# A change to a kernel

A Trainium2 kernel in Tile. Each change is traced through the code before it is run; then its result is given, and at the end why.

## The inputs

From the reference program:

~~~python
kernel_name = 'mk_adj_seq_d2_adj_256_48dfc1'
~~~

The reference program's inputs, by name, type and shape:

~~~text
x: float32 [64, 256, 256]
adj: int32 [64, 256, 256]
L0_gnn_W1: float32 [256, 256]
L0_gnn_a1: float32 [512, 1]
L0_gnn_W2: float32 [256, 256]
L0_gnn_a2: float32 [512, 1]
L0_gnn_w_ff1: float32 [256, 1024]
L0_gnn_b_ff1: float32 [1024]
L0_gnn_w_ff2: float32 [1024, 256]
L0_gnn_b_ff2: float32 [256]
L0_gnn_g_ln1: float32 [256]
L0_gnn_b_ln1: float32 [256]
L0_gnn_g_ln2: float32 [256]
L0_gnn_b_ln2: float32 [256]
L1_gnn_Wq: float32 [256, 256]
L1_gnn_bq: float32 [256]
L1_gnn_Wk: float32 [256, 256]
L1_gnn_bk: float32 [256]
L1_gnn_Wv: float32 [4, 256, 256]
L1_gnn_bv: float32 [4, 256]
L1_gnn_Wo: float32 [256, 256]
L1_gnn_bo: float32 [256]
L1_gnn_W1: float32 [256, 1024]
L1_gnn_b1: float32 [1024]
L1_gnn_W2: float32 [1024, 256]
L1_gnn_b2: float32 [256]
L1_gnn_g1: float32 [256]
L1_gnn_beta1: float32 [256]
L1_gnn_g2: float32 [256]
L1_gnn_beta2: float32 [256]
~~~

## The kernel

This version passes the check below. Parts that the changes do not touch are left out, as marked.

~~~python
import math
from contextlib import ExitStack
import concourse.bass as bass
import concourse.tile as tile
from concourse import mybir
from concourse.masks import make_identity
from concourse._compat import with_exitstack
F32 = mybir.dt.float32
I32 = mybir.dt.int32
AF = mybir.ActivationFunctionType
ALU = mybir.AluOpType
AX = mybir.AxisListType
PSUM = bass.MemoryType.PSUM
P = 128
NEG = -9000000000000000.0
ALPHA = 0.2
EPS = 1e-05
@with_exitstack
def general_path(
    ctx: ExitStack,
    tc: tile.TileContext,
    x, adj,
# ... lines 23 to 26 left out
):
    nc = tc.nc
    B, N, F = x.shape
    FF = g_wf1.shape[1]
    NR = t_Wv.shape[0]
    H = 8
    DH = F // H
    KB = F // P
    FB = FF // P
    NB = N // P
    G = 2
    T = G * NB
    TN = G * N
    HPB = P // DH
    assert F == 256 and N == 256 and TN == 512 and DH == 32
    const = ctx.enter_context(tc.tile_pool(name="gconst", bufs=1))
    io = ctx.enter_context(tc.tile_pool(name="gio", bufs=2))
    work = ctx.enter_context(tc.tile_pool(name="gwork", bufs=2))
    psum = ctx.enter_context(tc.tile_pool(name="gpsum", bufs=1, space=PSUM))
    ctx.enter_context(nc.allow_non_contiguous_dma(reason="vectors, once"))
    def bank(name):
        return psum.tile([P, 512], F32, tag="g", name=name, bufs=3)
    def load(u):
        xs = io.tile([P, T, F], F32, tag="xs", name="gxs")
        nc.sync.dma_start(xs, x[bass.ds(u * G, G)].rearrange("b (c p) f -> p (b c) f", p=P))
        af = io.tile([P, T, N], F32, tag="af", name="gaf")
        nc.gpsimd.dma_start(af, adj[bass.ds(u * G, G)].rearrange("b (c p) f -> p (b c) f", p=P))
        return xs, af
    ident = const.tile([P, P], F32, name="ident")
    make_identity(nc, ident)
    neg = const.tile([P, 1], F32, name="neg")
    nc.vector.memset(neg, NEG)
    mhalf = const.tile([P, T], F32, name="mhalf")
    nc.vector.memset(mhalf, -0.5)
    def weight(w, name):
        t = const.tile([P, w.shape[0] // P, w.shape[1]], F32, name=name)
        nc.scalar.dma_start(t, w.rearrange("(c p) f -> p c f", p=P))
        return t
    def column(v, name):
        n = v.shape[0] // P
        t = const.tile([P, n], F32, name=name)
        nc.scalar.dma_start(t, v.rearrange("(c p) -> p c", p=P))
        return t
    def row(v, name):
        n = v.shape[0]
        t = const.tile([P, n], F32, name=name)
        nc.scalar.dma_start(t, bass.AP(tensor=v.tensor, offset=v.offset, ap=[[0, P], [1, n]]))
        return t
    def gat_weights(W, a, name):
        we = const.tile([P, KB, F + 1], F32, name=f"{name}we")
        nc.scalar.dma_start(we[:, :, :F], W.rearrange("(c p) f -> p c f", p=P))
        ac = column(a.rearrange("f o -> (f o)"), f"{name}a")
        ar = work.tile([P, 2 * KB, P], F32, tag="v", name=f"{name}ar", bufs=1)
        nc.vector.tensor_copy(ar, ac[:, :, None].to_broadcast([P, 2 * KB, P]))
        wt = work.tile([P, KB, F], F32, tag="h1", name=f"{name}wt", bufs=1)
# ... lines 82 to 86 left out
        wa = const.tile([P, KB, P], F32, name=f"{name}wa")
# ... lines 88 to 106 left out
    wv = const.tile([P, KB, NR, F], F32, name="wv")
# ... lines 108 to 117 left out
    def to_features(src, name, scale=None, shift=None):
        dst = work.tile([P, KB, TN], F32, tag="hT", name=name, bufs=3)
        for k in range(KB):
            ps = bank(f"{name}p{k}")
            for t in range(T):
                nc.tensor.transpose(ps[:, t * P:(t + 1) * P], src[:, t, k * P:(k + 1) * P], ident)
            if scale is None:
                nc.vector.tensor_copy(dst[:, k, :], ps)
            else:
                nc.vector.tensor_scalar(dst[:, k, :], ps, scale[:, k:k + 1], shift[:, k:k + 1],
                                        op0=ALU.mult, op1=ALU.add)
        return dst
    def adjacency(u, af):
        aT, off = [], []
        for b in range(G):
# ... lines 133 to 137 left out
            a = work.tile([P, NB * N], F32, tag="aT", name=f"aT{u}_{b}", bufs=4)
            nc.scalar.copy(a, ps)
            o = work.tile([P, NB * N], I32, tag="off", name=f"off{u}_{b}", bufs=2)
# ... lines 141 to 144 left out
    def gat_weighted(u, l, hT, weights, off):
# ... lines 146 to 150 left out
        wh = work.tile([P, T, F + 1], F32, tag="wh", name=f"wh{name}")
# ... lines 152 to 157 left out
        s = work.tile([P, T, N], F32, tag="s", name=f"s{name}")
# ... lines 159 to 162 left out
        nm = work.tile([P, T], F32, tag="nm", name=f"nm{name}")
        z = work.tile([P, T], F32, tag="z", name=f"z{name}")
        rz = work.tile([P, T], F32, tag="rz", name=f"rz{name}")
# ... lines 166 to 179 left out
    def add_blocks(u, name, y, res, b, lhs, rhs, n):
        ps = bank(f"{name}{u}_{b}")
        for i in range(NB):
            t = b * NB + i
            for k in range(n):
                nc.tensor.matmul(ps[:, i * F:(i + 1) * F], lhs(t, k), rhs(b, k),
                                 start=(k == 0), stop=(k == n - 1))
        bt = slice(b * NB, (b + 1) * NB)
        nc.vector.tensor_tensor(y[:, bt, :].rearrange("p t f -> p (t f)"), ps,
                                res[:, bt, :].rearrange("p t f -> p (t f)"), ALU.add)
    def normed(u, l, y):
        st = work.tile([P, T, 6], F32, tag="st", name=f"st{u}_{l}")
        mv = work.tile([P, T, 2], F32, tag="mv", name=f"mv{u}_{l}")
        ve = work.tile([P, T], F32, tag="ve", name=f"ve{u}_{l}")
        rs = work.tile([P, T], F32, tag="rs", name=f"rs{u}_{l}")
        for t in range(T):
            nc.vector.bn_stats(st[:, t, :], y[:, t, :])
            nc.vector.bn_aggr(mv[:, t, :], st[:, t, :])
        nc.vector.tensor_scalar(ve, mv[:, :, 1], EPS, None, op0=ALU.add)
        nc.gpsimd.tensor_tensor(rs, ve, mhalf, ALU.pow)
        for t in range(T):
            nc.vector.tensor_scalar(y[:, t, :], y[:, t, :], mv[:, t, 0:1], rs[:, t:t + 1],
                                    op0=ALU.subtract, op1=ALU.mult)
        return y
    def affine(u, l, xn, g, b):
        r = work.tile([P, T, F], F32, tag="res", name=f"res{u}_{l}")
        nc.gpsimd.tensor_mul(r, xn, g[:, None, :].to_broadcast([P, T, F]))
        nc.gpsimd.tensor_add(r, r, b[:, None, :].to_broadcast([P, T, F]))
        return r
    def feed_forward(u, l, hT, wi, bi, func, wo_, res):
        h1 = work.tile([P, FB, TN], F32, tag="h1", name=f"h1{u}_{l}", bufs=1)
# ... lines 211 to 216 left out
        y = work.tile([P, T, F], F32, tag="y", name=f"yf{u}_{l}")
# ... lines 218 to 221 left out
    def attention(u, hT, aT):
        qk = []
        for w, c, name in ((wq, bq, "q"), (wk, bk, "k")):
            d = work.tile([P, KB, TN], F32, tag=name, name=f"{name}{u}", bufs=1)
# ... lines 226 to 233 left out
        v = work.tile([P, T, NR * F], F32, tag="v", name=f"v{u}", bufs=1)
# ... lines 235 to 243 left out
        oT = work.tile([P, KB, TN], F32, tag="oT", name=f"oT{u}", bufs=1)
        isd = 1.0 / math.sqrt(DH)
        def weighted(b, h):
            m, a = divmod(h, HPB)
            hp = slice(a * DH, (a + 1) * DH)
            n = f"{u}_{b}_{h}"
            ps = psum.tile([P, NB, N], F32, tag="s", name=f"sp{n}", bufs=2)
            for i in range(NB):
                i0 = b * N + i * P
                nc.tensor.matmul(ps[:, i, :], q[hp, m, i0:i0 + P],
                                 k_[hp, m, b * N:(b + 1) * N], start=True, stop=True)
            nm = work.tile([P, 3, NB], F32, tag="hm", name=f"hm{n}", bufs=4)
            nc.vector.tensor_reduce(nm[:, 0, :], ps, AX.X, ALU.max)
            nc.vector.tensor_scalar(nm[:, 0, :], nm[:, 0, :], -isd, None, op0=ALU.mult)
            e = work.tile([P, NB, N], F32, tag="e", name=f"e{n}", bufs=3)
            for i in range(NB):
                nc.scalar.activation(e[:, i, :], ps[:, i, :], AF.Exp, bias=nm[:, 0, i:i + 1],
                                     scale=isd, accum_out=nm[:, 1, i:i + 1])
            nc.vector.reciprocal(nm[:, 2, :], nm[:, 1, :])
            nc.gpsimd.tensor_mul(e, e, nm[:, 2, :, None].to_broadcast([P, NB, N]))
            return e
        def applied(b, h, e, po):
            m, a = divmod(h, HPB)
            hp = slice(a * DH, (a + 1) * DH)
            n = f"{u}_{b}_{h}"
            pt = psum.tile([P, NB * N], F32, tag="pt", name=f"pt{n}", bufs=2)
            for j in range(NB):
                for i in range(NB):
                    nc.tensor.transpose(pt[:, j * N + i * P:j * N + (i + 1) * P],
                                        e[:, i, j * P:(j + 1) * P], ident)
            er = work.tile([P, NR, NB * N], F32, tag="er", name=f"er{n}", bufs=2)
            for r in range(NR):
                nc.vector.scalar_tensor_tensor(er[:, r, :], aT[b], float(r), pt,
                                               op0=ALU.is_equal, op1=ALU.mult)
            for r in range(NR):
                for j in range(NB):
                    nc.tensor.matmul(po[hp, m, :],
                                     v[:, b * NB + j, r * F + h * DH:r * F + (h + 1) * DH],
                                     er[:, r, j * N:(j + 1) * N],
                                     start=(r == 0 and j == 0),
                                     stop=(r == NR - 1 and j == NB - 1))
        heads = [(b, h) for b in range(G) for h in range(H)]
        ahead = [weighted(*heads[0]), weighted(*heads[1])]
        for n, (b, h) in enumerate(heads):
            if h == 0:
                po = psum.tile([P, KB, N], F32, tag="o", name=f"po{u}_{b}")
# ... lines 290 to 295 left out
    with tc.For_i(0, B // G, 1) as at:
# ... lines 297 to 301 left out
        hT = work.tile([P, KB, TN], F32, tag="hT", name=f"gT{u}", bufs=3)
# ... lines 303 to 311 left out
        y = work.tile([P, T, F], F32, tag="y", name=f"yg{u}")
# ... lines 313 to 324 left out
        y = work.tile([P, T, F], F32, tag="y", name=f"yo{u}")
# ... lines 326 to 336 left out
def narrow_path(
    ctx: ExitStack,
    tc: tile.TileContext,
    x, adj,
# ... lines 341 to 344 left out
):
    nc = tc.nc
    B, N, F = x.shape
    FF = g_wf1.shape[1]
    H = 8
    DH = F // H
    KB = F // P
    FB = FF // P
    NB = N // P
    G = 2
    T = G * NB
    TN = G * N
    NG = B // G
    HPB = P // DH
    WX = F + 4
    WH = F + 2
    assert F == 256 and N == 256 and TN == 512 and DH == 32
    const = ctx.enter_context(tc.tile_pool(name="const", bufs=1))
    io = ctx.enter_context(tc.tile_pool(name="io", bufs=2))
    work = ctx.enter_context(tc.tile_pool(name="work", bufs=2))
    psum = ctx.enter_context(tc.tile_pool(name="psum", bufs=1, space=PSUM))
    ctx.enter_context(nc.allow_non_contiguous_dma(reason="vectors, once"))
    def bank(name):
        return psum.tile([P, 512], F32, tag="g", name=name, bufs=6)
    Q = P // 32
    def load_x(u):
        xq = io.tile([P, KB, TN], F32, tag="xq", name=f"xq{u}", bufs=1)
        xu = x[G * u:G * (u + 1)].rearrange("b (n r) (k q c) -> q k r (b n) c", r=32, k=KB, c=32)
        for q in range(Q):
            for k in range(KB):
                nc.sync.dma_start(xq[q * 32:(q + 1) * 32, k, :].rearrange("r (n c) -> r n c", c=32), xu[q, k])
        g[u].update(xq=xq)
    def load_rows(u):
        y = io.tile([P, T, F], F32, tag="y", name=f"y{u}", bufs=4)
        nc.sync.dma_start(y, x[G * u:G * (u + 1)].rearrange("b (c p) f -> p (b c) f", p=P))
        g[u].update(y=y)
    def load_adjacency(u):
        aq = io.tile([P, T, N], I32, tag="aq", name=f"aq{u}", bufs=1)
        au = adj[G * u:G * (u + 1)].rearrange("b (n r) (j q c) -> q b r j n c", r=32, j=NB, c=32)
        for q in range(Q):
            for b in range(G):
                nc.sync.dma_start(
                    aq[q * 32:(q + 1) * 32, b * NB:(b + 1) * NB, :].rearrange("r j (n c) -> r j n c", c=32),
                    au[q, b])
        g[u].update(aq=aq)
    def load_first():
        h1 = work.tile([P, FB, TN], F32, tag="h1", name="first", bufs=1)
        for u in range(2):
            y = io.tile([P, T, F], F32, tag="y", name=f"y{u}", bufs=4)
            nc.sync.dma_start(y, x[G * u:G * (u + 1)].rearrange("b (c p) f -> p (b c) f", p=P))
            af = h1[:, 2 * u:2 * u + 2, :].rearrange("p c (t n) -> p (c t) n", t=2)
            nc.gpsimd.dma_start(af, adj[G * u:G * (u + 1)].rearrange("b (c p) f -> p (b c) f", p=P))
            g[u].update(y=y, aq=af)
    ident = const.tile([P, P], F32, name="ident")
    make_identity(nc, ident)
    ones = const.tile([P, DH], F32, name="ones")
    nc.vector.memset(ones, 1.0)
    mhalf = const.tile([P, T], F32, name="mhalf")
    nc.vector.memset(mhalf, -0.5)
    low = const.tile([P, KB * N // 32], F32, name="low")
    nc.gpsimd.memset(low, 0.0)
    lowg = const.tile([P, T], F32, name="lowg")
    nc.gpsimd.memset(lowg, 0.0)
    high = const.tile([P, T], F32, name="high")
    nc.gpsimd.memset(high, 0.0)
    other = const.tile([P, NG], F32, name="other")
    def weight(w, name):
        t = const.tile([P, w.shape[0] // P, w.shape[1]], F32, name=name)
        nc.sync.dma_start(t, w.rearrange("(c p) f -> p c f", p=P))
        return t
    def columns(vs, name, queue, tag):
        ns = [v.shape[0] // P for v in vs]
        rows = work.tile([P, KB, TN], F32, tag=tag, name=f"{name}r", bufs=1)[:, 0, 0:P]
        t = const.tile([P, sum(ns)], F32, name=name)
# ... lines 419 to 427 left out
    def row(v, name, t=None):
        n = v.shape[0]
        if t is None:
            t = const.tile([P, n], F32, name=name)
        nc.sync.dma_start(t, bass.AP(tensor=v.tensor, offset=v.offset, ap=[[0, P], [1, n]]))
        return t
    def gat_weights():
        w1s = work.tile([P, KB, F], F32, tag="hT", name="gw1")
        nc.scalar.dma_start(w1s, g_W1.rearrange("(c p) f -> p c f", p=P))
        w2e = work.tile([P, KB, WX], F32, tag="wh", name="gw2e")
        nc.sync.dma_start(w2e[:, :, :F], g_W2.rearrange("(c p) f -> p c f", p=P))
        a1, a2 = columns([v.rearrange("f o -> (f o)") for v in (g_a1, g_a2)], "ga", nc.scalar, "k")
        def transposed(w, name):
            wt = work.tile([P, KB, F], F32, tag="e", name=f"{name}t")
            for c in range(KB):
                ps = bank(f"{name}tp{c}")
                for k in range(KB):
                    nc.tensor.transpose(ps[:, k * P:(k + 1) * P], w[:, k, c * P:(c + 1) * P], ident)
                nc.vector.tensor_copy(wt[:, c, :], ps[:, :F])
            return wt
# ... lines 448 to 455 left out
        we = const.tile([P, KB, WX], F32, name="gwe")
# ... lines 457 to 471 left out
    wv = const.tile([P, KB, 2, F], F32, name="wv")
# ... lines 473 to 479 left out
    def seven(w, name):
        h = FF // 2
        a11, a12, a21, a22 = (w[:, k, o * h:(o + 1) * h] for o in range(2) for k in range(2))
        s1, s2, s4 = (const.tile([P, h], F32, name=f"{name}s{n}") for n in (1, 2, 4))
        nc.gpsimd.tensor_tensor(s1, a21, a22, ALU.add)
        nc.gpsimd.tensor_tensor(s2, s1, a11, ALU.subtract)
        nc.gpsimd.tensor_tensor(s4, a12, s2, ALU.subtract)
        nc.gpsimd.tensor_tensor(a21, a11, a21, ALU.subtract)
        return a11, a12, a22, s1, s2, a21, s4
    def seven_out(w, name):
        h = F // 2
        b11, b12, b21, b22 = (w[:, k * FB // 2:(k + 1) * FB // 2, o * h:(o + 1) * h]
                              for k in range(2) for o in range(2))
        t1, t2, t4 = (const.tile([P, FB // 2, h], F32, name=f"{name}t{n}") for n in (1, 2, 4))
        nc.gpsimd.tensor_tensor(t1, b12, b11, ALU.subtract)
        nc.gpsimd.tensor_tensor(t2, b22, t1, ALU.subtract)
        nc.gpsimd.tensor_tensor(t4, b21, t2, ALU.subtract)
        nc.gpsimd.tensor_tensor(b12, b22, b12, ALU.subtract)
        return b11, b21, b22, t1, t2, b12, t4
    def shifted(w, blocks, shift, bias, name):
        ps = bank(f"{name}sp{blocks[0]}")
        for f in blocks:
            for k in range(KB):
                nc.tensor.matmul(ps[:, f:f + 1], w[:, k, f * P:(f + 1) * P], shift[:, k:k + 1],
                                 start=(k == 0), stop=(k == KB - 1))
        fs = slice(blocks[0], blocks[-1] + 1)
        nc.vector.tensor_tensor(bias[:, fs], bias[:, fs], ps[:, fs], ALU.add)
    def scaled(w, scale):
        for k in range(KB):
            nc.gpsimd.tensor_scalar(w[:, k], w[:, k], scale[:, k:k + 1], 1.0, op0=ALU.mult, op1=ALU.mult)
# ... lines 510 to 535 left out
    rows = work.tile([P, T, 2 * F], F32, tag="v", name="rows", bufs=1)
    for n, (rb, v) in enumerate(((rb1, g_bf2), (rb2, t_bo), (rb3, t_b2))):
        nc.gpsimd.tensor_add(rb, rb, row(v, None, rows[:, n, :F]))
    mark = {}
    def behind(*names):
        stack = ExitStack()
        for n in names:
            stack.enter_context(tc.issue_after(mark[n].ins))
        return stack
    def to_features(src, name):
        dst = work.tile([P, KB, TN], F32, tag="hT", name=name)
        for k in range(KB):
            ps = bank(f"{name}p{k}")
            for t in range(T):
                nc.tensor.transpose(ps[:, t * P:(t + 1) * P], src[:, t, k * P:(k + 1) * P], ident)
            (nc.vector.tensor_copy if k else nc.scalar.copy)(dst[:, k, :], ps)
        return [dst[:, k] for k in range(KB)]
    def adjacency(u, aq):
        aT = work.tile([P, T, N], I32, tag="aT", name=f"aT{u}")
        nc.vector.transpose(aT.rearrange("p t n -> p (t n)"), aq.rearrange("p t n -> p (t n)"))
        return aT
    def normed_features(u, l, xn, natural=False, queues=(nc.sync,)):
        yt = work.tile([P, Q, KB, T, 32], F32, tag="yt", name=f"yt{u}_{l}", bufs=1)
# ... lines 559 to 562 left out
        if natural:
            hT = work.tile([P, KB, TN], F32, tag="hT", name=f"hT{u}_{l}")
            to = hT.rearrange("c k (t a r) -> c (k t) a r", a=Q, r=32)
            for q in range(Q):
                for a in range(Q):
                    move = nc.gpsimd.tensor_copy if q == a else nc.sync.dma_start
                    move(to[q * 32:(q + 1) * 32, :, a], yt[a * 32:(a + 1) * 32, q].rearrange("c k t r -> c (k t) r"))
            return [hT[:, k] for k in range(KB)]
        hT = work.tile([P, Q, KB, T, 32], F32, tag="hT", name=f"hT{u}_{l}")
        n = 0
        for q in range(Q):
            for a in range(Q):
                to, at = hT[q * 32:(q + 1) * 32, a], yt[a * 32:(a + 1) * 32, q]
                if q == a:
                    nc.gpsimd.tensor_copy(to, at)
                else:
                    mark["placed"] = queues[n % len(queues)].dma_start(to, at)
                    n += 1
        return [hT[:, :, k].rearrange("p a t r -> p t a r") for k in range(KB)]
    def early_first(z):
        d = g[z]
        d["aT"] = work.tile([P, T, N], I32, tag="aT", name=f"aT{z}")
        for b in range(G):
            ps = bank(f"aTp{z}_{b}")
            for j in range(NB):
                for i in range(NB):
                    nc.tensor.transpose(ps[:, j * N + i * P:j * N + (i + 1) * P],
                                        d["aq"][:, b * NB + i, j * P:(j + 1) * P], ident)
            nc.scalar.copy(d["aT"][:, b * NB:(b + 1) * NB, :].rearrange("p t n -> p (t n)"), ps)
        d["xT"] = to_features(d["y"], f"xT{z}")
    def checked(u, aq):
        a = aq.rearrange("p t n -> p (t n)")
        nc.vector.scalar_tensor_tensor(a, a, 1.0, a, op0=ALU.subtract, op1=ALU.mult,
                                       accum_out=other[:, u:u + 1])
    def projected(u, hT, blocks, xp):
        if xp is None:
            xp = work.tile([P, T, WX], F32, tag="wh", name=f"xp{u}")
        for t in blocks:
            ps = bank(f"xpp{u}_{t}")
            for k in range(KB):
                nc.tensor.matmul(ps[:, :WX], hT[k][:, t * P:(t + 1) * P], gwe[:, k, :],
                                 start=(k == 0), stop=(k == KB - 1))
            nc.scalar.copy(xp[:, t, :], ps[:, :WX])
        return xp
    def score_rows(u, l, wh, c):
        rows = bank(f"rows{u}_{l}")
        for t in range(T):
            nc.tensor.transpose(rows[:, t * P:(t + 1) * P],
                                wh[:, t, c:c + 1].to_broadcast([P, P]), ident)
        return rows
    def gat_softmax(u, l, wh, rows, c, w, aT):
        name = f"{u}_{l}"
        s = (work.tile([P, T, N], F32, tag="s", name=f"s{name}", bufs=1) if u > 1 else
             work.tile([P, 2 * T, N], F32, tag="e", name=f"s{name}")[:, :T])
        z = work.tile([P, T], F32, tag="z", name=f"z{name}")
# ... lines 618 to 633 left out
    def gat_first(u, s, xp, hp=None, blocks=range(T)):
        if hp is None:
            hp = work.tile([P, T, WX], F32, tag="wh", name=f"hp{u}")
        for t in blocks:
            b, i = divmod(t, NB)
            ps = bank(f"hpp{u}_{t}")
            for j in range(NB):
                nc.tensor.matmul(ps[:, :WH], s[:, b * NB + j, i * P:(i + 1) * P],
                                 xp[:, b * NB + j, :WH], start=(j == 0), stop=(j == NB - 1))
            nc.scalar.copy(hp[:, t, :WH], ps[:, :WH])
        return hp
    def add_blocks(u, name, y, b, lhs, rhs, n):
        ps = bank(f"{name}{u}_{b}")
        for i in range(NB):
            t = b * NB + i
            for k in range(n):
                nc.tensor.matmul(ps[:, i * F:(i + 1) * F], lhs(t, k), rhs(b, k),
                                 start=(k == 0), stop=(k == n - 1))
        yb = y[:, b * NB:(b + 1) * NB, :].rearrange("p t f -> p (t f)")
        mark["summed"] = nc.vector.tensor_tensor(yb, ps, yb, ALU.add)
    def normed(u, l, y, blocks=range(T)):
        n, t0 = f"{u}_{l}_{blocks[0]}", blocks[0]
        bt = slice(t0, t0 + len(blocks))
        st = work.tile([P, T, 6], F32, tag="st", name=f"st{n}")
        mv = work.tile([P, T, 2], F32, tag="mv", name=f"mv{n}")
        rs = work.tile([P, T], F32, tag="rs", name=f"rs{n}")
        nm = work.tile([P, T], F32, tag="nm", name=f"nm{n}")
        for t in blocks:
            nc.vector.bn_stats(st[:, t, :], y[:, t, :])
            nc.vector.bn_aggr(mv[:, t, :], st[:, t, :])
        nc.gpsimd.tensor_scalar(rs[:, bt], mv[:, bt, 1], EPS, 0.0, op0=ALU.add, op1=ALU.add)
        nc.gpsimd.tensor_tensor(rs[:, bt], rs[:, bt], mhalf[:, bt], ALU.pow)
        nc.vector.scalar_tensor_tensor(nm[:, bt], mv[:, bt, 0], -1.0, rs[:, bt],
                                       op0=ALU.mult, op1=ALU.mult)
        for t in blocks:
            mark["normed"] = nc.scalar.activation(y[:, t, :], y[:, t, :], AF.Identity,
                                                  bias=nm[:, t:t + 1], scale=rs[:, t:t + 1])
        if l == 3:
            nc.gpsimd.tensor_add(high[:, bt], high[:, bt], mv[:, bt, 0])
    def affine(y, g_, b_):
        nc.vector.tensor_mul(y, y, g_[:, None, :].to_broadcast(list(y.shape)))
        nc.vector.tensor_add(y, y, b_[:, None, :].to_broadcast(list(y.shape)))
    def hidden_seven(u, l, hT, w, bi, func, h1, tt):
        a11, a12, a22, s1, s2, s3, s4 = w
        quarter = [[hT[k][:, b * NB:(b + 1) * NB] for b in range(G)] for k in range(KB)]
        def moving(n):
            return tt[:, n * N:(n + 1) * N].rearrange("p (t a r) -> p t a r", t=NB, r=32)
        def sub(n, x_, y_):
            nc.vector.tensor_tensor(moving(n), x_, y_, ALU.subtract)
        sub(0, quarter[0][1], quarter[0][0])
        sub(1, quarter[1][1], moving(0))
        sub(2, quarter[1][1], quarter[0][1])
        sub(3, quarter[1][0], moving(1))
        halves = range(2)
        one, two = ([None, None] for _ in halves)
        def out(h, o, b):
            f = o * FB // 2 + 2 * h
            return h1[:, f:f + 2, b * N:(b + 1) * N]
        def product(ps, h, w_, m, first):
            for i in range(2):
                f = 2 * h + i
                nc.tensor.matmul(ps[:, i * N:(i + 1) * N], w_[:, f * P:(f + 1) * P], m,
                                 start=first and i == 0, stop=True,
                                 skip_group_check=True)
        def pair(ps):
            return ps.rearrange("p (f n) -> p f n", f=2)
        def copied(h, o, b, ps):
            mark["copied"] = nc.scalar.copy(out(h, o, b), pair(ps))
        def added(h, o, b):
            mark["added"] = nc.vector.tensor_tensor(out(h, o, b), pair(one[h]), out(h, o, b), ALU.add)
        def done(h, o, b, ps=None):
            for i in range(2):
                f = o * FB // 2 + 2 * h + i
                y = h1[:, f, b * N:(b + 1) * N]
                nc.scalar.activation(y, y if ps is None else ps[:, i * N:(i + 1) * N], func,
                                     bias=bi[:, f:f + 1])
        def step(name):
            n, h = name[0], "ab".index(name[1])
            if n == "2":
                two[h] = bank(f"h1b{u}_{l}_{h}")
                product(two[h], h, a12, quarter[1][0], True)
                copied(h, 0, 0, two[h])
            elif n == "1":
                one[h] = bank(f"h1a{u}_{l}_{h}")
                product(one[h], h, a11, quarter[0][0], True)
                added(h, 0, 0)
            elif n == "5":
                product(two[h], h, s1, moving(0), True)
                copied(h, 1, 1, two[h])
                mark["fifth"] = mark["copied"]
            elif n == "3":
                product(two[h], h, s4, quarter[1][1], False)
                copied(h, 0, 1, two[h])
            elif n == "6":
                product(one[h], h, s2, moving(1), False)
                added(h, 0, 1)
                for f in range(2 * h, 2 * h + 2):
                    nc.scalar.activation(h1[:, f, :], h1[:, f, :], func, bias=bi[:, f:f + 1])
            elif n == "7":
                product(one[h], h, s3, moving(2), False)
                added(h, 1, 1)
                done(h, 1, 1)
            else:
                product(one[h], h, a22, moving(3), False)
                done(h, 1, 0, one[h])
        def steps(names):
            for name in names.split():
                step(name)
        return steps
    def hidden_out_block(u, l, y, h1, wo_, t):
        b, i = divmod(t, NB)
        if i == 0:
            hidden_ps[u, l] = bank(f"yfp{l}_{u}_{b}")
        ps = hidden_ps[u, l]
        for k in range(FB):
            nc.tensor.matmul(ps[:, i * F:(i + 1) * F], h1[:, k, t * P:(t + 1) * P], wo_[:, k, :],
                             start=(k == 0), stop=(k == FB - 1))
        if i == NB - 1:
            yb = y[:, b * NB:(b + 1) * NB, :].rearrange("p t f -> p (t f)")
            nc.vector.tensor_tensor(yb, ps, yb, ALU.add)
    def hidden_out_seven(u, l, y, h1, w, s1, s2, s3, s4):
        b11, b21, b22, t1, t2, t3, t4 = w
        K2, F2 = FB // 2, F // 2
        a11, a12, a21, a22 = (h1[:, k * K2:(k + 1) * K2, b * N:(b + 1) * N]
                              for b in range(2) for k in range(2))
        nc.vector.tensor_tensor(s1, a21, a22, ALU.add)
        nc.vector.tensor_tensor(s2, s1, a11, ALU.subtract)
        nc.vector.tensor_tensor(s4, a12, s2, ALU.subtract)
        mark["quarters"] = nc.vector.tensor_tensor(s3, a11, a21, ALU.subtract)
        def product(ps, a, w_, first):
            for i in range(NB):
                for k in range(K2):
                    nc.tensor.matmul(ps[:, i * F2:(i + 1) * F2], a[:, k, i * P:(i + 1) * P], w_[:, k, :],
                                     start=first and i == 0 and k == 0, stop=True, skip_group_check=True)
        def added(b, o, ps):
            yq = y[:, b * NB:(b + 1) * NB, o * F2:(o + 1) * F2]
            nc.vector.tensor_tensor(yq, ps[:, :F].rearrange("p (i f) -> p i f", i=NB), yq, ALU.add)
        n = f"{l}_{u}"
        one = bank(f"yf1{n}")
        product(one, a11, b11, True)
        added(0, 0, one)
        yield
        two = bank(f"yf3{n}")
        product(two, s1, t1, True)
        added(1, 1, two)
        yield
        ps = bank(f"yf2{n}")
        product(ps, a12, b21, True)
        added(0, 0, ps)
        yield
        product(one, s2, t2, False)
        added(0, 1, one)
        yield
        product(two, s4, b22, False)
        added(0, 1, two)
        yield
        product(one, s3, t3, False)
        added(1, 1, one)
        yield
        product(one, a22, t4, False)
        added(1, 0, one)
        yield
    hidden_ps = {}
    def hidden_out(u, l, y, h1, wo_):
        for t in range(T):
            hidden_out_block(u, l, y, h1, wo_, t)
    def queries_keys(u, hT):
        qk = []
        for w, c, name in ((wq, bq, "q"), (wk, bk, "k")):
            d = work.tile([P, KB, TN], F32, tag=name, name=f"{name}{u}", bufs=1)
            for m in range(KB):
                ps = bank(f"{name}p{u}_{m}")
                for k in range(KB):
                    nc.tensor.matmul(ps, w[:, k, m * P:(m + 1) * P], hT[k],
                                     start=(k == 0), stop=(k == KB - 1))
                nc.scalar.activation(d[:, m, :], ps, AF.Identity, bias=c[:, m:m + 1])
            qk.append(d)
        return qk
    def values(u, hT, blocks, v=None):
        if v is None:
            v = work.tile([P, T, 2 * F], F32, tag="v", name=f"v{u}", bufs=1)
        wvf = wv.rearrange("p c r f -> p c (r f)")
        for t in blocks:
            ps = bank(f"vp{u}_{t}")
            for k in range(KB):
                nc.tensor.matmul(ps, hT[k][:, t * P:(t + 1) * P], wvf[:, k, :],
                                 start=(k == 0), stop=(k == KB - 1))
            nc.vector.tensor_tensor(v[:, t, :], ps, rbv, ALU.add)
        return v
    isd = 1.0 / math.sqrt(DH)
    def weighted(u, b, m, q, k_, aT):
        n = f"{u}_{b}_{m}"
        ps = [bank(f"sp{n}_{a}") for a in range(HPB)]
        for j in range(NB):
            j0 = b * N + j * P
            for a in range(HPB):
                hp = slice(a * DH, (a + 1) * DH)
                nc.tensor.matmul(ps[a][:, j * N:(j + 1) * N], k_[hp, m, j0:j0 + P],
                                 q[hp, m, b * N:(b + 1) * N], start=True, stop=True)
        e = work.tile([P, HPB, NB * N], F32, tag="e", name=f"e{n}")
        ea = work.tile([P, HPB, NB * N], F32, tag="ea", name=f"ea{n}")
        ab = aT[:, b * NB:(b + 1) * NB, :].rearrange("p t n -> p (t n)")
        for a in range(HPB):
            mark[f"exp{b * KB + m}"] = nc.scalar.activation(e[:, a, :], ps[a], AF.Exp, scale=isd)
        for a in range(0, HPB, 2):
            nc.vector.tensor_tensor(ea[:, a:a + 2, :], e[:, a:a + 2, :],
                                    ab[:, None, :].to_broadcast([P, 2, NB * N]), ALU.mult)
        es = work.tile([P, HPB, N], F32, tag="es", name=f"es{n}")
        mark[f"summed{b * KB + m}"] = nc.vector.tensor_add(es, e[:, :, 0:N], e[:, :, N:2 * N])
        return e, ea, es
    def applied(b, m, v, e, ea, es, po, zo):
        terms = [(j, v[:, b * NB + j, r * F + m * P:r * F + (m + 1) * P], w)
                 for r, w in ((0, e), (1, ea)) for j in range(NB)]
        for n, (j, vs, w) in enumerate(terms):
            for a in range(HPB):
                hp = slice(a * DH, (a + 1) * DH)
                nc.tensor.matmul(po[hp, m * N:(m + 1) * N], vs[:, hp], w[:, a, j * N:(j + 1) * N],
                                 start=(n == 0), stop=(n == len(terms) - 1))
        for a in range(HPB):
            nc.tensor.matmul(zo[a * DH:(a + 1) * DH, m * N:(m + 1) * N], ones, es[:, a, :],
                             start=True, stop=True)
    def divided(u, b, po, zo, oT):
        rz = work.tile([P, KB * N], F32, tag="rz", name=f"rz{u}_{b}", bufs=1)
        rq = work.tile([P, KB * N // 32], F32, tag="rq", name=f"rq{u}_{b}")
        nc.vector.transpose(rz, zo)
        nc.vector.reciprocal(rq, rz.rearrange("p (n r) -> p n r", r=32)[:, :, 0])
        nc.gpsimd.tensor_add(low, low, rq)
        nc.vector.transpose(rz.rearrange("p (n r) -> p n r", r=32),
                            rq[:, :, None].to_broadcast([P, KB * N // 32, 32]))
        mark[f"divided{b}"] = nc.vector.tensor_tensor(
            oT[:, :, b * N:(b + 1) * N], po.rearrange("p (m n) -> p m n", m=KB),
            rz.rearrange("p (m n) -> p m n", m=KB), ALU.mult)
    def early(z):
        d = g[z]
        xT = work.tile([P, KB, TN], F32, tag="hT", name=f"xT{z}")
        nc.vector.transpose(xT.rearrange("p k n -> p (k n)"), d["xq"].rearrange("p k n -> p (k n)"))
        d["xT"] = [xT[:, k] for k in range(KB)]
    def early_adjacency(z):
        g[z]["aT"] = adjacency(z, g[z]["aq"])
    def project(z, blocks=range(T)):
        d = g[z]
        d["xp"] = projected(z, d["xT"], blocks, d.get("xp"))
    def first_rows(z):
        g[z]["rows"] = score_rows(z, 0, g[z]["xp"], F + 2)
    def first_softmax(z):
        d = g[z]
        d["s"] = gat_softmax(z, 0, d["xp"], d["rows"], F + 3, WH, d["aT"])
    def first_scores(z):
        first_rows(z)
        first_softmax(z)
    def second_rows(z):
        g[z]["rows"] = score_rows(z, 1, g[z]["hp"], F)
    def second_softmax(z):
        d = g[z]
        d["s"] = gat_softmax(z, 1, d["hp"], d["rows"], F + 1, F, d["aT"])
    def second_scores(z):
        second_rows(z)
        second_softmax(z)
    def second_sums(x_, on_tensor=False):
        d = g[x_]
        s, hp, y = d["s"], d["hp"], d["y"]
        for b in range(G):
            add_blocks(x_, "ygp", y, b,
                       lambda t, k: s[:, t // NB * NB + k, t % NB * P:(t % NB + 1) * P],
                       lambda b, k: hp[:, b * NB + k, :F], NB)
        normed(x_, 0, y)
        if on_tensor:
            next(fold)
        d["hT"] = to_features(y, f"h1T{x_}") if on_tensor else normed_features(x_, 0, y)
    left = []
    def out_pieces(u, y, h1, last):
        if u == NG - 2:
            s = [work.tile([P, T, N], F32, tag="s", name=f"sq{u}", bufs=1),
                 work.tile([P, T, WX], F32, tag="wh", name=f"wq{u}")[:, :, :N]]
            s += [io.tile([P, T, N], F32, tag=t, name=f"sq{u}_{t}", bufs=1) for t in ("xq", "aq")]
        else:
            s = [work.tile([P, HPB, NB * N], F32, tag=t, name=f"{t}q{u}")[:, :, i * N:(i + 1) * N]
                 for t in ("e", "ea") for i in range(2)]
        for n, _ in enumerate(hidden_out_seven(u, 1, y, h1, w2s, *s)):
            if last and n in (4, 6):
                finish(u, y, n // 6)
            yield
    def stored(u, y, bt):
        affine(y[:, bt, :], rg4, rb4)
        b = slice(G * u + bt.start // NB, G * u + bt.stop // NB)
        nc.sync.dma_start(out[b].rearrange("b (c p) f -> p (b c) f", p=P), y[:, bt, :])
    def finish(u, y, b):
        normed(u, 3, y, range(b * NB, (b + 1) * NB))
        stored(u, y, slice(b * NB, (b + 1) * NB))
    def first_hidden(x_):
        X = g[x_]
        hT = X["hT"]
        if x_ == 0:
            hT = [h.rearrange("p (t a r) -> p t a r", t=T, r=32) for h in hT]
        X["h1"] = work.tile([P, FB, TN], F32, tag="h1", name=f"h1{x_}_0", bufs=1)
        tt = work.tile([P, Q, KB, T, 32], F32, tag="yt", name=f"tt{x_}_0", bufs=1)
        return hidden_seven(x_, 0, hT, wf1s, bf1, AF.Relu, X["h1"],
                            tt.rearrange("p q k t r -> p (q k t r)"))
    def piece():
        if left:
            next(left[0], None)
    def turn(y_, x_, z):
        Y, X, Z = (g.get(u) for u in (y_, x_, z))
        hT = Y["hT"]
        q, k_ = queries_keys(y_, hT)
        quads = [(b, m) for b in range(G) for m in range(KB)]
        oT = q
        acc = [None] * G
        e = {}
        def scores(n):
            e[n] = weighted(y_, *quads[n], q, k_, Y["aT"])
        def sums(n):
            b, m = quads[n]
            if m == 0:
                acc[b] = [psum.tile([P, 512], F32, tag=t_, name=f"{t_}{y_}_{b}") for t_ in ("po", "zo")]
            applied(b, m, v, *e.pop(n), *acc[b])
            if m == KB - 1:
                divided(y_, b, *acc[b], oT)
        scores(0)
        if Z:
            early(z)
        if z + 1 < NG:
            load_x(z + 1)
        v = values(y_, hT, range(T))
        scores(1)
        first = first_hidden(x_) if X else lambda names: piece()
        piece()
        sums(0)
        first("2a 1a 5a")
        scores(2)
        sums(1)
        first("3a 6a 2b 1b")
        first("7a 5b 3b 4a 6b")
        scores(3)
        if waiting:
            with behind("summed1", "exp2"):
                normed(waiting[0][0], 3, waiting[0][1])
        sums(2)
        first("7b")
        if Z:
            project(z, range(0, T // 2))
        first("4b")
        sums(3)
        if Z:
            early_adjacency(z)
        y = Y["y"]
        def out_(b):
            add_blocks(y_, "yop", y, b, lambda t, k: oT[:, k, t * P:(t + 1) * P],
                       lambda b, k: wo[:, k, :], KB)
        out_(0)
        piece()
        if Z:
            project(z, range(T // 2, T))
        out_(1)
        if Z:
            first_rows(z)
        normed(y_, 2, y)
        if X:
            hT = normed_features(y_, 2, y, queues=(nc.sync, nc.scalar))
        if Z:
            with behind("transposed", "placed"):
                first_softmax(z)
        if X:
            affine(X["y"], rg1, rb1)
        else:
            piece()
            hT = to_features(y, f"h3T{y_}")
            hT = [h.rearrange("p (t a r) -> p t a r", t=T, r=32) for h in hT]
        affine(y, rg3, rb3)
        if X:
            hidden_out(x_, 0, X["y"], X["h1"], wf2)
        h1 = work.tile([P, FB, TN], F32, tag="h1", name=f"h1{y_}_1", bufs=1)
        tt = work.tile([P, HPB, NB * N], F32, tag="e", name=f"tt{y_}_1")
        second = hidden_seven(y_, 1, hT, w1s, b1, AF.Gelu, h1, tt.rearrange("p a n -> p (a n)"))
        second("2a 1a 2b 1b 5a 5b 3a 3b 6a 6b")
        if Z:
            Z["hp"] = gat_first(z, Z["s"], Z["xp"], None, range(0, T // 2))
        second("7a 7b")
        if Z:
            gat_first(z, Z["s"], Z["xp"], Z["hp"], range(T // 2, T))
        second("4a 4b")
        if X:
            with behind("fifth"):
                normed(x_, 1, X["y"])
            X["hT"] = (normed_features(x_, 1, X["y"], natural=True) if Z
                       else to_features(X["y"], f"h2T{x_}"))
        if Z:
            checked(z, Z["aq"])
        if z + 1 < NG:
            load_adjacency(z + 1)
        if waiting:
            with behind("added"):
                stored(*waiting.pop(), slice(0, T))
        if z + 1 < NG:
            load_rows(z + 1)
        if Z:
            second_rows(z)
        pieces = out_pieces(y_, y, h1, y_ >= NG - 2)
        if y_ == NG - 2:
            left.append(pieces)
            affine(X["y"], rg2, rb2)
            return
        for n, _ in enumerate(pieces):
            if Z and n == 2:
                second_softmax(z)
            if Z and n == 5:
                second_sums(z)
        if not X:
            return
        with behind("summed", "quarters"):
            affine(X["y"], rg2, rb2)
        waiting.append((y_, y))
    waiting = []
    def first_sums(z):
        g[z]["hp"] = gat_first(z, g[z]["s"], g[z]["xp"])
    with tc.manual_schedule(engines={mybir.EngineType.PE, mybir.EngineType.SP}):
        for stage in (early_first, project, first_scores):
            stage(0)
        early_first(1)
        next(fold)
        for stage in (project, first_scores):
            stage(1)
        first_sums(0)
        next(fold)
        second_scores(0)
        first_sums(1)
        next(fold)
        second_scores(1)
        second_sums(0, on_tensor=True)
        with behind("summed"):
            for u in range(2):
                checked(u, g[u]["aq"])
        affine(g[0]["y"], rg1, rb1)
        load_x(2)
        load_rows(2)
        load_adjacency(2)
        first_hidden(0)("2a 1a 2b 1b 5a 5b 3a 3b 6a 6b 7a 7b 4a 4b")
        hidden_out(0, 0, g[0]["y"], g[0]["h1"], wf2)
        normed(0, 1, g[0]["y"])
        second_sums(1)
        g[0]["hT"] = to_features(g[0]["y"], "h2T0")
        affine(g[0]["y"], rg2, rb2)
        next(fold)
        for u in range(NG):
            turn(u, u + 1, u + 2)
    c = work.tile([P, 4], F32, tag="mv", name="checks")
    for n, v in enumerate((low, lowg, high, other)):
        nc.vector.tensor_reduce(c[:, n:n + 1], v, AX.X, ALU.add)
    s = work.tile([P, 1], F32, tag="ve", name="checked")
    nc.vector.tensor_reduce(s, c[:, 0:3], AX.X, ALU.add)
    good = work.tile([P, 2], F32, tag="z", name="good")
    nc.vector.tensor_scalar(good[:, 0:1], s, 1e30, None, op0=ALU.is_le)
    nc.vector.tensor_scalar(good[:, 1:2], c[:, 3:4], 0.0, None, op0=ALU.is_le)
    nc.vector.tensor_tensor(good[:, 0:1], good[:, 0:1], good[:, 1:2], ALU.mult)
    ps = bank("goodp")
    nc.tensor.matmul(ps[:1, :1], good[:, 0:1], ones[:, 0:1], start=True, stop=True)
    nc.vector.tensor_scalar(bad, ps[:1, :1], -1.0, float(P), op0=ALU.mult, op1=ALU.add)
@with_exitstack
def tile_gat_layer__then__relational_attention_layer(ctx: ExitStack, tc: tile.TileContext, *args):
    nc = tc.nc
    keep = ctx.enter_context(tc.tile_pool(name="keep", bufs=1))
    bad = keep.tile([1, 1], I32, name="bad")
    narrow_path(tc, *args, bad)
    with tc.If(nc.values_load(bad[0:1, 0:1], min_val=0, max_val=P) > 0):
        general_path(tc, *args)
_INS = [
    "x", "adj",
    "L0_gnn_W1", "L0_gnn_a1", "L0_gnn_W2", "L0_gnn_a2", "L0_gnn_w_ff1", "L0_gnn_b_ff1",
    "L0_gnn_w_ff2", "L0_gnn_b_ff2", "L0_gnn_g_ln1", "L0_gnn_b_ln1", "L0_gnn_g_ln2", "L0_gnn_b_ln2",
    "L1_gnn_Wq", "L1_gnn_bq", "L1_gnn_Wk", "L1_gnn_bk", "L1_gnn_Wv", "L1_gnn_bv",
    "L1_gnn_Wo", "L1_gnn_bo", "L1_gnn_W1", "L1_gnn_b1", "L1_gnn_W2", "L1_gnn_b2",
    "L1_gnn_g1", "L1_gnn_beta1", "L1_gnn_g2", "L1_gnn_beta2",
]
def kernel(**inputs):
    import numpy as _np
    import concourse.bacc as _bacc
    from concourse.bass_utils import run_bass_kernel_spmd as _run
    nc = _bacc.Bacc("TRN2", target_bir_lowering=False, num_devices=1)
    arrays, args = {}, []
    for name in _INS:
        a = _np.ascontiguousarray(inputs[name])
        arrays[f"in_{name}_dram"] = a
        args.append(nc.dram_tensor(f"in_{name}_dram", a.shape, mybir.dt.from_np(a.dtype), kind="ExternalInput").ap())
    shape = inputs["x"].shape
    args.append(nc.dram_tensor("out_0_dram", shape, F32, kind="ExternalOutput").ap())
    with tile.TileContext(nc) as tc:
        tile_gat_layer__then__relational_attention_layer(tc, *args)
    r = _run(nc, [arrays], core_ids=[0])
    return r.results[0]["out_0_dram"]
~~~

## The check

Each version is built for the chip and then run in the instruction-level simulator with its race detector on. The run must end, and the outputs must be finite and agree with the reference within bounds. A version can fail by a data race, a semaphore race, a deadlock, NaN or inf, wrong values, a read of memory that it has not written, or a refusal by the build. The simulator fills memory that was never written with NaN and refuses most reads of bytes that still belong to an earlier tile. Tile gives a tile its slot at its first write; tiles of one tag take their slots in the order in which the code first writes them, while other ready work may be reordered; a deadlock over slots is found when the kernel is built. The race detector takes semaphore waits and drains, with what follows from them, as order. Queue order serves between TensorE's matmuls and transposes, except in the row-tile case below; on another engine it does not order a compute instruction's write after an earlier compute instruction's read, whatever the distance. It also counts as data races, when nothing orders them, two engines on one PSUM bank and 32-partition quadrant, reads included; two matmuls from different row tiles of one tiling mode into one bank and quadrant; and two Pool instructions in which different Q7 cores both read or both write the same 16 partitions, the cores being counted from each operand's start partition. A wait on an engine's compute instruction covers its earlier compute instructions. Most reads of SBUF or PSUM bytes last written under another tensor's name are refused, padding included.

## Change 1, to the kernel above

~~~diff
--- before.py
+++ after.py
@@ -962,14 +962,12 @@
         first("2a 1a 5a")
         scores(2)
         sums(1)
-        first("3a 6a 2b 1b")
-        first("7a 5b 3b 4a 6b")
+        first("3a 6a 2b 1b 7a 5b 6b 3b 4a 7b")
         scores(3)
         if waiting:
             with behind("summed1", "exp2"):
                 normed(waiting[0][0], 3, waiting[0][1])
         sums(2)
-        first("7b")
         if Z:
             project(z, range(0, T // 2))
         first("4b")
~~~

### Trace

1. The diff has two hunks, both in `turn`.
 - Hunk A merges two `first(...)` calls. The old sequence was "3a 6a 2b 1b", then "7a 5b 3b 4a 6b". The new one is "3a 6a 2b 1b 7a 5b 6b 3b 4a 7b". It touches tile `h1` (tag "h1", bufs=1), the scratch `tt` (tag "yt"), and banks `one[h]`, `two[h]` (tag "g", bufs=6).
 - Hunk B removes `first("7b")` after `sums(2)`; 7b now comes before `scores(3)`. It touches bank `one[1]` and `h1`.
 - Inside the merged string, 6b also moves in front of 3b.

2. Sizes. The steps use f = o * FB // 2 + 2 * h + i, with h and i in 0..1. Four f values per o give FB = 8 and FF = 1024, so `h1` is [128, 8, 512] and `a11` has 512 columns. `out(h, o, b)` is `h1[:, f:f+2, b*256:(b+1)*256]` with f = 4o + 2h.

3. Hunk B, bank slots. Are there enough "g" banks for `scores(3)`, which takes four? The last use of `two[0]` is 3a, that of `one[0]` is 4a and that of `two[1]` is 3b, all before `scores(3)`. Only `one[1]` stays open, until 4b. That leaves 5 of 6 slots, and the order of first writes of the tag (two[1], one[1], then the four score banks) is unchanged. No slot cycle arises here.

4. Hunk B, the value of 7b. `product(one[h], h, s3, moving(2), False)` adds to `one[1]`, and the later 4b adds `moving(3)`. Does 7b still follow 6b in the accumulation? Yes: 6b, 3b, 4a, 7b. Then `added(1, 1, 1)` reads `out(1,1,1)` = `h1[:, 6:8, 256:512]`, which 5b wrote through `copied(h, 1, 1, two[h])`. 5b precedes it. 7b itself is sound, and `moving(2)` was filled by `sub(2, ...)` when `hidden_seven` was called.

5. Hunk A, half a. The order is 2a 1a 5a, 3a 6a, 7a, 4a. For 6a, `added(0, 0, 1)` reads `out(0,0,1)` = `h1[:, 0:2, 256:512]`, which 3a wrote through `copied(h, 0, 1, two[h])`. This half keeps its order.

6. Hunk A, half b, traced as writes to `h1`:
 - 2b: `copied(h, 0, 0, two[h])` writes `h1[:, 2:4, 0:256]`.
 - 1b: `added(h, 0, 0)` reads and writes the same bytes.
 - 5b: `copied(h, 1, 1, two[h])` writes `h1[:, 6:8, 256:512]`.
 - 6b: `added(h, 0, 1)` runs `nc.vector.tensor_tensor(out(h, o, b), pair(one[h]), out(h, o, b), ALU.add)` on `h1[:, 2:4, 256:512]`.
 - 3b: `copied(h, 0, 1, two[h])` writes `h1[:, 2:4, 256:512]`, after 6b.

7. Question: does anything write `h1[:, 2:4, 256:512]` before 6b reads it? In half a, f for o=0 is 0:2 and for o=1 is 4:6, so neither covers 2:4. The activations of 6a cover f in range(0, 2). `done` in 7a covers f = 4, 5. Nothing else in `turn` touches `X["h1"]` until `hidden_out`. So no writer comes first.

8. Might the tile carry valid bytes from earlier? `first_hidden` makes a fresh tile each time: `X["h1"] = work.tile([P, FB, TN], F32, tag="h1", name=f"h1{x_}_0", bufs=1)`. In turn(0,1,2) its name is `h11_0`, and the single slot was last used by `h10_0`, written under `first_hidden(0)` and read by `hidden_out(0, 0, ...)`. The bytes at columns 256:512 of blocks 2 and 3 therefore still belong to `h10_0`.

9. Could scheduling put 3b's copy before 6b's add? Both touch the same bytes of one tile, and the code issues the add first. The dependency tracking makes the later ScalarE copy wait for the add, a write after a read, so the code order is kept on every schedule. The add waits for the tile's slot through 2a's first write, so no unordered access appears first.

10. Beyond the read: 6b's `nc.scalar.activation(h1[:, f, :], ...)` would also run before 3b's copy overwrites the second quarter with unactivated partial sums. Values would be wrong as well, but later than the stale read. The prologue call `first_hidden(0)("2a 1a 2b 1b 5a 5b 3a 3b 6a 6b 7a 7b 4a 4b")` and `second(...)` keep 3b before 6b, so the first failing place is turn 0.

11. Weighing. The bank count and the move of 7b close. The swap of 6b and 3b makes VectorE read `h1[:, 2:4, 256:512]` of `h11_0` with no write under that name, on every schedule. The forecast is a refused read of bytes still held by an earlier tile, met before the wrong values could be compared. Left-out lines (parts of `gat_softmax`, `normed_features`) write no part of this tile, as it is local to `g[x_]["h1"]`.

Verdict before the run: it reads memory that it has not written, or goes out of bounds (chance of passing: 2 in 100).

### Result

The version read memory that it had not written, or went out of bounds.

~~~text
RuntimeError: Attempt to read data for sbuf tensor h11_0_853 (id: 101) accessed memory that's potentially conflicting with
  - h10_0_552 (line 928, id: 71)
~~~

## Trying a fix

Step 6 found it: the refused tensor `h11_0_853` is `h11_0`, and `h10_0_552` is its slot's earlier owner. Put 3b before 6b. Separately, merging `first` leaves the last turn six `piece()` calls for seven pieces, skipping `finish(u, y, 1)`; two calls restore its old sequence.

~~~diff
--- before.py
+++ after.py
@@ -963,5 +963,6 @@
         scores(2)
         sums(1)
-        first("3a 6a 2b 1b 7a 5b 6b 3b 4a 7b")
+        first("3a 6a 2b 1b 7a 5b 3b 6b 4a 7b")
+        piece()
         scores(3)
         if waiting:
@@ -969,4 +970,5 @@
                 normed(waiting[0][0], 3, waiting[0][1])
         sums(2)
+        piece()
         if Z:
             project(z, range(0, T // 2))
~~~

The copy of 3b now writes the quarter before 6b adds to it, while the merged call and the early 7b remain. Before the last turn `left` is empty, so both added calls do nothing; there they restore eight calls for seven pieces, in the passing order. At `scores(3)` only `one[1]` stays open beside four score banks, within six. A small risk remains in how the earlier 7b shifts the scheduling of the other engines. Chance of passing: 93 in 100.

The patched version passed the check.

The run confirms the pair of edits: 3b before 6b, and eight `piece()` calls in the last turn. The merged call and the early 7b stay, so it cures without added order; it was not run on a chip. Neither edit was run alone, so the piece-count fault rests on the code. The forecast's "only `one[1]` stays open" fails in the last turn, where `one` and `two` of `hidden_out_seven` are open: with four score banks, exactly six.

## Why change 1 failed

The rule that decides the case is the check's: most reads of SBUF or PSUM bytes last written under another tensor's name are refused, and VectorE's read of `h11_0` in 6b is one of them. Before the change, "7a 5b 3b 4a 6b" kept the copy of 3b ahead of the in-place add of 6b.

The second fault has another rule: a generator does only as much as it is advanced. `hidden_out_seven` yields seven times, and in the last turn every `first(...)` is a `piece()`. Before the change there were eight calls, one to spare. The merge and the removed `first("7b")` took two away, and nothing after the turns drains `left`. The product of `a22` and `t4` and the store in `finish(u, y, 1)` for unit `NG - 2` would have been skipped.

A chip would be harmed (not run): the add would use stale data. 3b would then overwrite the summed and activated block with a bare copy of `two[1]`, losing the `one[1]` part, the bias and the activation before `hidden_out` reads it. The skipped piece would leave one batch entry of the output without its store.

The trace in hindsight. Steps 6 to 8 decided the refused read. The trace missed the second effect of the merge: it treated `first` only as `hidden_seven` and never took the turn in which `X` is missing. Step 3's "Only `one[1]` stays open" therefore holds only in turns with `X`, and step 11's closing of the move of 7b left out the lost `piece()` call. Step 1 also counts two hunks where the printed diff has one with two edited places. The patched version keeps 7b before `scores(3)` and passes, so that move was harmless once the calls were given back. Step 11's remark on left-out lines rests on unseen code.

To carry over. When a string or list of named steps is reordered, list for each step the quarter it reads and writes, and check that every accumulate-in-place step still follows the copy that first fills its quarter in this tile. When calls are merged or removed, also count what each call does in the turns where its function is replaced by another.
